# A change to a kernel

A Trainium2 kernel in raw Bass. Each change is traced through the code before it is run; then its result is given, and at the end why.

## The inputs

From the reference program:

~~~python
kernel_name = 'mk_vit_tower_postln_d1_tok_img768_r4_d856a1'
~~~

The reference program's inputs, by name, type and shape:

~~~text
x: float32 [16, 3, 96, 96]
L0_tok_pl_w: float32 [192, 3, 16, 16]
L0_tok_pl_b: float32 [192]
L0_tok_pl_dw: float32 [192, 1, 3, 3]
L0_tok_pl_pw: float32 [192, 192, 1, 1]
L0_tok_pl_pwb: float32 [192]
L0_tok_pg_w1: float32 [192, 768, 1, 1]
L0_tok_pg_b1: float32 [192]
L0_tok_pg_dw: float32 [192, 1, 3, 3]
L0_tok_pg_pw: float32 [192, 192, 1, 1]
L0_tok_pg_pwb: float32 [192]
L0_tok_pg_w2: float32 [192, 192, 1, 1]
L0_tok_pg_b2: float32 [192]
L0_tok_alpha: float32 [1, 192, 1, 1]
L0_tok_f1_dw: float32 [192, 1, 3, 3]
L0_tok_f1_pw: float32 [192, 192, 1, 1]
L0_tok_f1_pwb: float32 [192]
L0_tok_f2_dw: float32 [192, 1, 3, 3]
L0_tok_f2_pw: float32 [192, 192, 1, 1]
L0_tok_f2_pwb: float32 [192]
L0_tok_f3_dw: float32 [192, 1, 3, 3]
L0_tok_f3_pw: float32 [192, 192, 1, 1]
L0_tok_f3_pwb: float32 [192]
L0_tok_ln_g: float32 [192]
L0_tok_ln_b: float32 [192]
L0_tok_cls: float32 [1, 1, 192]
L0_attn_proj_w: float32 [192, 192]
L0_attn_proj_b: float32 [192]
L0_ffn_v_w: float32 [192]
L0_ffn_v_b: float32 []
L0_ffn_gate_w: float32 [192, 8]
L0_ffn_gate_b: float32 [8]
L0_ffn_w1: float32 [8, 192, 768]
L0_ffn_b1: float32 [8, 768]
L0_ffn_w2: float32 [8, 768, 192]
L0_ffn_b2: float32 [8, 192]
L0_ffn_out_w: float32 [2, 192]
L0_ffn_out_b: float32 [192]
L0_ffn_bk_scale: float32 [192]
~~~

## The kernel

This version passes the check below. Parts that the changes do not touch are left out, as marked.

~~~python
from contextlib import ExitStack
import numpy as np
import concourse.bass as bass
from concourse import mybir
F32 = mybir.dt.float32
F32R = mybir.dt.float32r
I32 = mybir.dt.int32
ALU = mybir.AluOpType
ACT = mybir.ActivationFunctionType
AX = mybir.AxisListType
P = 128
B, CIN, PATCH, G = 16, 3, 16, 6
NPX = G * G * B
HPX = NPX // 2
HB = B // 2
D = 192
DB = D - P
KP = CIN * PATCH * PATCH
KT = KP // P
TOK = NPX + B
NT = -(-TOK // P)
LAST = NPX - (NT - 1) * P
SEQ = G * G + 1
E, F = 8, 768
FK = F // P
EPS = 1e-5
K1 = NPX + 1
XW = 2 * P
S = (2 * K1 + E * (P - 1)) // P
NEAR = 2
SPEC = 64 + E + 1
CEN, LGT = D + 1, 2 * D + 1
TW = LGT + E + 1
PE_TAPS = [(-1, 0), (-1, -1), (-1, 1)]
PE_HELPS = [(0, 1), (1, 0), (1, 1), (2, 0), (2, 1)]
TAPS = [(0, 0)] + [(dy, dx) for dy in (-1, 0, 1) for dx in (-1, 0, 1) if (dy, dx) != (0, 0)]
V = {}
# ... lines 38 to 40 left out
    V[_name] = _n
    _n += _w
NVEC = _n
R_TRI, R_ONE, R_THR, R_IOTA, R_VALID = 0, 2 * P, 3 * P, 3 * P + E * E * NT, 3 * P + E * E * NT + S * (E - 1)
R_HOME, R_SPARE = R_VALID + NT * E, R_VALID + NT * E + 2 * NT
R_COL, R_OFF = R_SPARE + S, R_SPARE + S + NEAR * P
R_POW = R_OFF + NT
NROUTE = R_POW + S
def tower(nc, x, vec, rows, had, w1t, plw, pw, projw, cls, ident, layout, route, w1, b1, w2, b2, outw, xd, yd, out):
    with ExitStack() as ctx:
        def sb(name, shape, dt=F32):
            return ctx.enter_context(nc.sbuf_tensor(name, shape, dt))
        def sem(name):
            return ctx.enter_context(nc.semaphore(name))
        ps = ctx.enter_context(nc.psum_tensor("ps", [P, 8, 512], F32))
        psf = ps[:].rearrange("p k n -> p (k n)")
        vecs = sb("vecs", [P, NVEC])
        rowb = sb("rowb", [P, 2 * D + E])
        had_s = sb("had_s", [P, 2, 256])
        w1t_s = sb("w1t_s", [P, 2, CIN * D])
# ... lines 61 to 63 left out
        pw_s = sb("pw_s", [P, 6, 2, D])
        proj_s = sb("proj_s", [P, 2, D])
        projb_s = sb("projb_s", [1, D])
        id_s = sb("id_s", [P, P])
# ... lines 68 to 73 left out
        act_a, act_b = conv[:, 0], conv[:, 1]
        loc = conv[:, 2]
        glob = sb("glob", [P, 2, NPX])
        gate = sb("gate", [P, 8])
# ... lines 78 to 82 left out
        wt = sb("wt", [P, 2, TW])
        wsum = sb("wsum", [P, 2, 2])
        unit = sb("unit", [P, P])
        base = sb("base", [P, D])
        bsum = sb("bsum", [P, 2])
# ... lines 88 to 90 left out
        shared = zc[:, NT - 1, 0:D]
# ... lines 92 to 98 left out
        zero = sb("zero", [P, XW])
# ... lines 100 to 125 left out
        warm = sb("warm", [P, 1])
# ... lines 127 to 150 left out
        d_had, d_vec, d_plw, d_pw, d_misc, d_proj, d_ffn, d_cls, d_rows, d_route, d_w1, d_w2 = [
            sem("ld_" + n) for n in ("had", "vec", "plw", "pw", "misc", "proj", "ffn", "cls", "rows", "route", "w1", "w2")]
# ... lines 153 to 168 left out
        pw_ev = sem("pw_ev")
        gates = sem("gates")
        mixed = sem("mixed")
# ... lines 172 to 175 left out
        zeroed = sem("zeroed")
        attn_mm = sem("attn_mm")
        attn_rdy = sem("attn_rdy")
        tok_mm = sem("tok_mm")
        cen_mm = sem("cen_mm")
        wt_rdy = sem("wt_rdy")
        base_rdy = sem("base_rdy")
        bsum_rdy = sem("bsum_rdy")
        wturn_mm = sem("wturn_mm")
        bturn_mm = sem("bturn_mm")
        xf_rdy = sem("xf_rdy")
        wl_mm = sem("wl_mm")
        wl_rdy = sem("wl_rdy")
# ... lines 189 to 191 left out
        ones_row = sem("ones_row")
# ... lines 193 to 199 left out
        padded = sem("padded")
# ... lines 201 to 224 left out
        fin_rdy = sem("fin_rdy")
        def vcol(name, i=0, rows=slice(0, P)):
            return vecs[rows, V[name] + i:V[name] + i + 1]
        A, LO, HI = slice(0, P), slice(0, DB), slice(DB, P)
# ... lines 229 to 232 left out
        sq_out = arena[:, 0:2 * NT * CEN].rearrange("p (c t n) -> p c t n", c=2, t=NT)
        raw_ps = (psf[:, 512:1024].rearrange("p (t c) -> p t c", t=2)[:, :, D:TW - CEN], ps[:, 5:8, D:TW - CEN])
        wturn_ps = (ps[:, 2, 0:2 * P], ps[LO, 2, 2 * P:])
        bturn_ps = (ps[:, 6, 0:2 * P], ps[LO, 7, 0:2 * P])
        attn_ps = ps[:, 3, 0:D]
        wl_ps = [ps[:, b, 0:2 * (E + 1)].rearrange("p (k e) -> p k e", k=2) for b in (3, 0)]
        v_ps = ps[0:DB, 7, 320:320 + SEQ]
        combt_ps = psf[0:SPEC, 5 * 512:5 * 512 + NT * P]
        rank_ps = ps[:, 2, 0:(NT + 1) * E].rearrange("p (t e) -> p t e", t=NT + 1)
# ... lines 242 to 246 left out
        def load_y(queue, t):
            w = min(P, K1 - t * P)
            row = 1 + 2 * t * P
            queue.dma_start(yg[0:w, t, :, :],
                            yd[row:row + 2 * w, :].rearrange("(p c) d -> p c d", c=2)).then_inc(d_yg[t], 16)
# ... lines 252 to 296 left out
            def link(ins):
                nonlocal n
                ins.then_inc(p_done, 1)
                n += 1
                pool.wait_ge(p_done, n)
# ... lines 302 to 334 left out
        def _(pool):
# ... lines 336 to 358 left out
            nc.gpsimd.memset(zc[:, :, D:D + 1], (D * EPS) ** 0.5).then_inc(padded, 1)
            pool.wait_ge(padded, 4)
            nc.gpsimd.memset(zc[:, NT - 1, 0:D], 0.0).then_inc(padded, 1)
            pool.wait_ge(padded, 5)
            nc.gpsimd.memset(sq[:], 1.0).then_inc(padded, 1)
            pool.wait_ge(padded, 6)
            nc.gpsimd.memset(wt[:, :, D:D + 1], 0.0).then_inc(padded, 1)
            pool.wait_ge(padded, 7)
            nc.gpsimd.memset(wt[DB:DB + 1, 1, D:D + 1], (D * EPS) ** 0.5).then_inc(padded, 1)
            pool.wait_ge(padded, 8)
            nc.gpsimd.memset(sent[:, :, :, D:D + 1], 1.0).then_inc(padded, 1)
            nc.gpsimd.memset(combp[:, :, SPEC - 1:SPEC], 1.0).then_inc(padded, 1)
            pool.wait_ge(d_route, 16)
            nc.gpsimd.tensor_copy(sent[:, :, :, D + 1],
                                  route_s[:, R_HOME:R_HOME + 2 * NT].rearrange("p (c t) -> p c t", c=2)).then_inc(padded, 1)
            def inverse_root(k, grp):
                ts = (slice(0, 2), slice(2, NT))[grp]
                pool.wait_ge(var_rdy, k + 1)
                nc.gpsimd.tensor_tensor(rstd[:, ts], var[:, ts], neghalf[:, ts], ALU.pow).then_inc(rstd_rdy, 1)
            pool.wait_ge(padded, 11)
            pool.wait_ge(pw_ev, 12)
            nc.gpsimd.memset(act_b[DB:DB + 1, 1, :], 1.0).then_inc(ones_row, 1)
            cr = slice(LAST, LAST + B)
            pool.wait_ge(d_rows, 16)
            pool.wait_ge(attn_rdy, 1)
            pool.wait_ge(d_cls, 16)
            pool.wait_ge(ones_row, 1)
            nc.gpsimd.tensor_tensor(base[:], rowb[:, D:2 * D], attn[:], ALU.add).then_inc(base_rdy, 1)
            pool.wait_ge(base_rdy, 1)
            nc.gpsimd.tensor_tensor(shared[cr, :], cls_s[cr, :], attn[cr, :], ALU.add).then_inc(base_rdy, 1)
            pool.wait_ge(base_rdy, 2)
            pool.wait_ge(bsum_rdy, 2)
            nc.gpsimd.tensor_scalar(base[:], base[:], bsum[:, 0:1], None, ALU.subtract).then_inc(base_rdy, 1)
            pool.wait_ge(base_rdy, 3)
            nc.gpsimd.tensor_scalar(shared[:, :], shared[:, :], bsum[:, 1:2], None, ALU.subtract).then_inc(base_rdy, 1)
            pool.wait_ge(base_rdy, 4)
            for k, (c, ts, done) in enumerate(((0, slice(0, 2), 2), (1, slice(0, 2), 4), (0, slice(2, NT), 7),
                                               (1, slice(2, NT), 10))):
                if k:
# ... lines 398 to 400 left out
            pool.wait_ge(d_clear, 16)
            pool.wait_ge(padded, 11)
            pool.wait_ge(copied, 2 * NT)
            pool.wait_ge(slots_rdy, 2)
# ... lines 405 to 422 left out
        def _(act):
# ... lines 424 to 432 left out
            for f in range(2):
                act.dma_start(ow[32 * f:32 * f + B, :], outw[f:f + 1, :].to_broadcast([B, D])).then_inc(d_ffn, 16)
                act.dma_start(bkr[32 * f:32 * f + B, :], bk_row.to_broadcast([B, D])).then_inc(d_ffn, 16)
            act.dma_start(ow[64:64 + E, :], b2).then_inc(d_ffn, 16)
            act.dma_start(ow[SPEC - 1:SPEC, :], rows[0:1, 3 * D + E:4 * D + E]).then_inc(d_ffn, 16)
            act.dma_start(bkr[SPEC - 1:SPEC, :], bk_row).then_inc(d_ffn, 16)
            act.wait_ge(d_vec, 16)
            nc.scalar.activation(gate[:, 0:2], vecs[:, V["alpha"]:V["alpha"] + 2], ACT.Tanh).then_inc(a_done, 1)
            for pt in range(2):
                act.wait_ge(had_mm, pt + 1)
                b = 4 + 2 * pt
                nc.scalar.copy(embed[:, pt:pt + 3:2, D:2 * D],
                               ps[:, b, 0:2 * D].rearrange("p (c n) -> p c n", c=2)).then_inc(had_cp, 1)
                nc.scalar.copy(embed[:, 4 + pt, D:2 * D], ps[:, b + 1, 0:D]).then_inc(had_cp, 1)
            def px(g):
                return slice(g * HPX, (g + 1) * HPX)
            def embed_out(g):
                for t in range(3):
                    act.wait_ge(emb_mm, 3 * g + t + 1)
                    nc.scalar.activation(act_a[:, t, px(g)], ps[:, 4 * g + t, 0:HPX], ACT.Gelu,
                                         bias=vcol("bias1", t)).then_inc(gelu1, 1)
                    act.wait_ge(gelu1, 3 * g + t + 1)
                    middle_tap(g, t, A, V["dw1"])
            def middle_tap(g, t, rows_, taps):
                nc.scalar.activation(act_b[rows_, t, px(g)], act_a[rows_, t, px(g)], ACT.Identity,
                                     scale=vecs[rows_, taps + 9 * t + 4:taps + 9 * t + 5]).then_inc(mid_tap, 1)
            def evacuate(n, bank, dst, rows_, func, bias, scale=1.0):
                act.wait_ge(pw_mm, n)
                nc.scalar.activation(dst, ps[rows_, bank, 0:HPX], func, bias=bias, scale=scale).then_inc(pw_ev, 1)
            def branches(g):
                b, n = 4 * g, 5 * g
                evacuate(n + 1, b + 2, loc[:, 2, px(g)], A, ACT.Gelu, vcol("bias2", 2))
                evacuate(n + 2, b + 1, loc[HI, 1, px(g)], HI, ACT.Gelu, vcol("bias2", 1, HI))
                evacuate(n + 2, b + 1, loc[LO, 1, px(g)], LO, ACT.Identity, vcol("bias2", 1, LO))
                evacuate(n + 3, b, loc[:, 0, px(g)], A, ACT.Identity, vcol("bias2", 0))
                if g == 0:
                    act.wait_ge(gates, 1)
                evacuate(n + 4, b + 2, glob[:, 0, px(g)], A, ACT.Identity, gate[:, 6:7], gate[:, 2:3])
                evacuate(n + 5, b + 3, glob[LO, 1, px(g)], LO, ACT.Identity, gate[LO, 7:8], gate[LO, 3:4])
            def fusion(f, g):
                n, b = 10 + 4 * f + 2 * g, 4 * g
                fn = ACT.Relu if f < 2 else ACT.Identity
                evacuate(n + 1, b, act_a[:, 0, px(g)], A, fn, vcol("fb", 2 * f))
                evacuate(n + 2, b + 1, act_a[LO, 1, px(g)], LO, fn, vcol("fb", 2 * f + 1, LO))
                if f == 0:
                    act.wait_ge(pw_ev, 12 + 2 * g + 2)
                    for t, rows_ in ((0, A), (1, LO)):
                        middle_tap(g, t, rows_, V["dwf"] + 18)
            embed_out(0)
            embed_out(1)
            branches(0)
            branches(1)
            act.wait_ge(attn_mm, 1)
            nc.scalar.copy(attn[:], attn_ps).then_inc(attn_rdy, 1)
            act.wait_ge(wturn_mm, 1)
            nc.scalar.copy(xf[:, 0, 0:2 * P], wturn_ps[0]).then_inc(xf_rdy, 1)
            nc.scalar.copy(xf[LO, 1, 0:2 * P], wturn_ps[1]).then_inc(xf_rdy, 1)
            fusion(0, 0)
            act.wait_ge(wl_mm, 1)
            nc.scalar.copy(wt[:, :, LGT:TW], wl_ps[0]).then_inc(wl_rdy, 1)
            act.wait_ge(base_rdy, 2)
            for k, src in enumerate((base[:], shared)):
                nc.scalar.activation(sq_out[:, k, 0, 0:D], src, ACT.Copy, scale=1.0 / D,
                                     accum_out=bsum[:, k:k + 1]).then_inc(bsum_rdy, 1)
            fusion(0, 1)
            act.wait_ge(bturn_mm, 1)
            nc.scalar.copy(xf[:, 0, 2 * P:], bturn_ps[0]).then_inc(xf_rdy, 1)
            nc.scalar.copy(xf[LO, 1, 2 * P:], bturn_ps[1]).then_inc(xf_rdy, 1)
            fusion(1, 0)
            fusion(1, 1)
            act.wait_ge(wl_mm, 2)
            nc.scalar.copy(s2[:], wl_ps[1][:, 0:1, :].to_broadcast([P, NT, E + 1])).then_inc(wl_rdy, 1)
            act.wait_ge(wl_rdy, 2)
            nc.scalar.copy(s2[LAST:LAST + B, NT - 1, :], wl_ps[1][LAST:LAST + B, 1, :]).then_inc(wl_rdy, 1)
            act.wait_ge(d_route, 16)
            nc.scalar.copy(tri[:], route_s[:, R_TRI:R_TRI + 3 * P].rearrange("p (k m) -> p k m", k=3)).then_inc(tri_rdy, 1)
            scale = D ** -0.5
            act.wait_ge(padded, 11)
            def square(c, t, src, rows_):
                nc.scalar.activation(sq_out[rows_, c, t, :], src, ACT.Square, scale=scale,
                                     accum_out=sq[rows_, c, t:t + 1]).then_inc(sq_rdy, 1)
            for g, tiles in enumerate(groups):
                for t in tiles:
# ... lines 516 to 520 left out
            for c in range(2):
                for t in range(NT):
                    act.wait_ge(root_rdy, 2 if t < 2 else 4)
                    nc.scalar.activation(sent[:, c, t, 0:D], zc[:, t, 0:D], ACT.Copy,
                                         scale=root[:, 1, t:t + 1]).then_inc(copied, 1)
# ... lines 526 to 529 left out
            def take_rows(i):
                act.wait_ge(xg_mm, i + 1)
                if i >= 2:
                    act.wait_ge(p1_mm, i - 1)
                nc.scalar.copy(xs[:, i % 2, :], xg_ps).then_inc(xs_rdy, 1)
            def first_gelu(i):
                act.wait_ge(p1_mm, i + 1)
                if i >= 2:
                    act.wait_ge(p2_mm, i - 1)
                nc.scalar.activation(hT[:, i % 2, :], p1_ps[i % 2], ACT.Gelu_apprx_tanh).then_inc(hT_rdy, 1)
# ... lines 540 to 558 left out
        def _(dve):
            n = 0
            def own(ins):
                nonlocal n
                n += 1
                ins.then_inc(v_done, 1)
                return n
            def link(ins):
                dve.wait_ge(v_done, own(ins))
            nc.vector.memset(zero[:], 0.0).then_inc(zeroed, 1)
            nc.vector.memset(ones[:], 1.0).then_inc(zeroed, 1)
            nc.vector.memset(unit[:], 0.0).then_inc(unit_rdy, 1)
            dve.wait_ge(unit_rdy, 1)
            nc.vector.memset(unit[DB:DB + 1, :], 1.0).then_inc(unit_rdy, 1)
            link(nc.vector.memset(mv[:], 0.0))
            dve.wait_ge(d_vec, 16)
            dve.wait_ge(a_done, 1)
            link(nc.vector.tensor_scalar(gate[:, 2:4], gate[:, 0:2], 1.0, 0.5, ALU.add, ALU.mult))
            link(nc.vector.tensor_scalar(gate[:, 0:2], gate[:, 2:4], -1.0, 1.0, ALU.mult, ALU.add))
            nc.vector.tensor_tensor(gate[:, 6:8], gate[:, 2:4], vecs[:, V["b_w2"]:V["b_w2"] + 2],
                                    ALU.mult).then_inc(gates, 1)
            def depthwise(src, dst, taps, tiles, help_at=None, mid=None):
                mark = {}
                def rect(buf, g, t, rows_, dy, dx, sy, sx):
                    y0, y1, x0, x1 = max(0, -dy), G - max(0, dy), max(0, -dx), G - max(0, dx)
                    v = buf[rows_, t, g * HPX:(g + 1) * HPX].rearrange("p (y x) -> p y x", y=G)
                    return v[:, y0 + sy:y1 + sy, (x0 + sx) * HB:(x1 + sx) * HB]
                mine = [tp for tp in TAPS if (help_at is None or tp not in PE_TAPS) and (mid is None or tp != (0, 0))]
                for m, (dy, dx) in enumerate(mine):
                    tap = (dy + 1) * 3 + dx + 1
                    for k, (g, t, rows_) in enumerate(tiles):
                        o, a = rect(dst, g, t, rows_, dy, dx, 0, 0), rect(src, g, t, rows_, dy, dx, dy, dx)
                        w = vecs[rows_, taps + 9 * t + tap:taps + 9 * t + tap + 1]
                        if m == 0 and mid is None:
                            ins = nc.vector.tensor_scalar(o, a, w, None, ALU.mult)
                        else:
                            if m == 0:
                                dve.wait_ge(mid_tap, mid + k + 1)
                            else:
                                dve.wait_ge(v_done, mark[k])
                            ins = nc.vector.scalar_tensor_tensor(out=o, in0=a, scalar=w, in1=o, op0=ALU.mult,
                                                                 op1=ALU.add)
                        if help_at is None and m == len(mine) - 1:
                            ins.then_inc(dw_done, 1)
                        else:
                            mark[k] = own(ins)
                if help_at is not None:
                    for k, (g, t, rows_) in enumerate(tiles):
                        dve.wait_ge(tap_mm, help_at + k + 1)
                        dve.wait_ge(v_done, mark[k])
                        c = slice(g * HPX + G * HB, (g + 1) * HPX)
                        nc.vector.tensor_tensor(dst[rows_, t, c], ps[rows_, 4 * g + 2 + t, G * HB:HPX],
                                                dst[rows_, t, c], ALU.add).then_inc(dw_done, 1)
            two = [(0, A), (1, LO)]
            def token_weights():
                last = pw_s[:, 5]
                gain = rowb[:, 0:D].unsqueeze(1).to_broadcast([P, 2, D])
                dve.wait_ge(d_pw, 16)
                dve.wait_ge(d_rows, 16)
                link(nc.vector.tensor_reduce(wsum[:, 0, :], last, AX.X, ALU.add))
                link(nc.vector.tensor_scalar(wsum[:, 0, :], wsum[:, 0, :], 1.0 / D, None, ALU.mult))
                link(nc.vector.tensor_tensor(wt[:, :, 0:D], last, wsum[:, 0, :].unsqueeze(2).to_broadcast([P, 2, D]),
                                             ALU.subtract))
                link(nc.vector.tensor_tensor(wt[:, :, CEN:LGT], wt[:, :, 0:D], gain, ALU.mult))
                link(nc.vector.tensor_reduce(wsum[:, 1, :], wt[:, :, CEN:LGT], AX.X, ALU.add))
                link(nc.vector.tensor_scalar(wsum[:, 1, :], wsum[:, 1, :], 1.0 / D, None, ALU.mult))
                nc.vector.tensor_tensor(wt[:, :, CEN:LGT], wt[:, :, CEN:LGT],
                                        wsum[:, 1, :].unsqueeze(2).to_broadcast([P, 2, D]), ALU.subtract).then_inc(wt_rdy, 1)
            at = 0
            for tiles in ([(0, 0, A)], [(0, 1, A)], [(0, 2, A), (1, 0, A)], [(1, 1, A), (1, 2, A)]):
                depthwise(act_a, act_b, V["dw1"], tiles, mid=at)
                at += len(tiles)
            for f in range(3):
                for g in range(2):
                    c = slice(g * HPX, (g + 1) * HPX)
                    if f == 0:
                        if g == 0:
                            token_weights()
                        dve.wait_ge(pw_ev, 6 * g + 6)
                        for t, rows_ in two:
                            nc.vector.scalar_tensor_tensor(out=act_a[rows_, t, c], in0=loc[rows_, t, c],
                                                           scalar=gate[rows_, t:t + 1], in1=glob[rows_, t, c],
                                                           op0=ALU.mult, op1=ALU.add).then_inc(mixed, 1)
                        dve.wait_ge(mixed, 2 * g + 2)
                    else:
                        dve.wait_ge(pw_ev, 12 + 4 * (f - 1) + 2 * g + 2)
                    if f == 2:
                        for t, rows_ in two:
                            nc.vector.tensor_tensor(glob[rows_, t, c], act_a[rows_, t, c], loc[rows_, t, c],
                                                    ALU.add).then_inc(mixed, 1)
                        dve.wait_ge(mixed, 4 + 2 * g + 2)
                    src, dst = (act_a, act_a, glob)[f], act_b
                    depthwise(src, dst, V["dwf"] + 18 * f, [(g, t, r) for t, r in two],
                              2 * PE_HELPS.index((f, g)) if (f, g) in PE_HELPS else None,
                              6 + 2 * g if f == 1 else None)
            def norm_stats(src, tiles):
                for t, rows_ in tiles:
                    own(nc.vector.bn_stats(stats[rows_, t, :], src(t, rows_)))
                dve.wait_ge(v_done, n)
                for t, rows_ in tiles:
                    own(nc.vector.bn_aggr(mv[rows_, t, :], stats[rows_, t, :]))
                dve.wait_ge(v_done, n)
                ts = slice(tiles[0][0], tiles[-1][0] + 1)
                nc.vector.tensor_scalar(var[:, ts], mv[:, ts, 1], EPS, None, ALU.add).then_inc(var_rdy, 1)
            full = [(t, A) for t in range(NT)]
            dve.wait_ge(base_rdy, 4)
            for k, tiles in enumerate(groups):
                dve.wait_ge(root_rdy, 2 * k + 1)
# ... lines 667 to 671 left out
            def per_token(c):
                return root[:, c, :].unsqueeze(2).to_broadcast([P, NT, E + 1])
# ... lines 674 to 741 left out
            def stage_w1(i):
                expert = words[i // (S // 2)] >> (3 * (i % (S // 2))) & (E - 1)
                if i >= 2:
                    dve.wait_ge(p1_mm, i - 1)
                nc.vector.tensor_copy(w1_cur[:, i % 2, :],
                                      w1_flat[:, bass.ds(expert * (2 * F), 2 * F)]).then_inc(w1_cur_rdy, 1)
# ... lines 748 to 787 left out
            def zt_src(t, r):
                return zt[r, t, :]
            q = NT - 1
            token_rows = full[:q] + [(q, slice(0, TOK - q * P))]
            def combine(tiles):
                for t, r in tiles:
                    dve.wait_ge(d_yg[t], 16 if t < q else 32)
                    for c in range(2):
                        dve.wait_ge(v_done, n)
                        own(nc.vector.scalar_tensor_tensor(out=zt[r, t, :], in0=yg[r, t, c, :],
                                                           scalar=wslot[r, c, t:t + 1], in1=zt[r, t, :],
                                                           op0=ALU.mult, op1=ALU.add))
                dve.wait_ge(v_done, n)
            def last_norm(tiles, k):
                dve.wait_ge(rstd_rdy, k)
                for t, r in tiles:
                    nc.vector.tensor_scalar(zt[r, t, :], zt[r, t, :], mv[r, t, 0:1], rstd[r, t:t + 1],
                                            ALU.subtract, ALU.mult).then_inc(fin_rdy, 1)
# ... lines 806 to 816 left out
        def _(pe):
# ... lines 818 to 829 left out
            def embed_half(g):
                for m in range(3):
                    for k in range(KT):
                        if m == 0:
                            pe.wait_ge(d_x[2 * g + k // (KT // 2)], 16)
                        if m == 1 and k == 0 and g == 0:
                            pe.wait_ge(had_cp, 4)
                        last = mm(ps[:, 4 * g + m, 0:HPX], embed[:, k, m * P:(m + 1) * P],
                                  x_s[:, k, g * HPX:(g + 1) * HPX], start=(k == 0), stop=(k == KT - 1))
                    last.then_inc(emb_mm, 1)
            def pointwise(conv_, src, g, bank, ka_tile, m, orows):
                c = slice(g * HPX, (g + 1) * HPX)
                mm(ps[orows, bank, 0:HPX], pw_s[:, conv_, 0, m], src[:, ka_tile, c], start=True, stop=False)
                mm(ps[orows, bank, 0:HPX], pw_s[:, conv_, 1, m], src[:, 1, c],
                   start=False, stop=True).then_inc(pw_mm, 1)
            MA, MB = slice(0, P), slice(P, D)
            def branches(g):
                b = 4 * g
                pe.wait_ge(dw_done, 3 * g + 3)
                c = slice(g * HPX, (g + 1) * HPX)
                mm(ps[:, b + 2, 0:HPX], pw_s[:, 1, 1, MA], act_b[:, 2, c], start=True, stop=False)
                mm(ps[:, b + 2, 0:HPX], pw_s[:, 1, 0, DB:D], act_b[:, 1, c], start=False, stop=True).then_inc(pw_mm, 1)
                mm(ps[HI, b + 1, 0:HPX], pw_s[:, 1, 1, MB], act_b[:, 2, c], start=True, stop=False, skip_group_check=True)
                mm(ps[LO, b + 1, 0:HPX], pw_s[:, 0, 0, MB], act_b[:, 0, c], start=True, stop=False, skip_group_check=True)
                mm(ps[:, b + 1, 0:HPX], pw_s[:].rearrange("p v k d -> p (v k d)")[:, D + P:2 * D + DB], act_b[:, 1, c],
                   start=False, stop=True, skip_group_check=True).then_inc(pw_mm, 1)
                pointwise(0, act_b, g, b, 0, MA, A)
                pe.wait_ge(pw_ev, 6 * g + 3)
                pointwise(2, loc, g, b + 2, 2, MA, A)
                pointwise(2, loc, g, b + 3, 2, MB, LO)
            def fusion(f, g):
                b = 4 * g
                src = act_b
                pe.wait_ge(dw_done, 6 + 4 * f + 2 * g + 2)
                pointwise(3 + f, src, g, b, 0, MA, A)
                pointwise(3 + f, src, g, b + 1, 0, MB, LO)
            def taps(f, g):
                if f == 0:
                    pe.wait_ge(mixed, 2 * g + 2)
                elif f == 1:
                    pe.wait_ge(pw_ev, 12 + 2 * g + 2)
                else:
                    pe.wait_ge(mixed, 4 + 2 * g + 2)
                pe.wait_ge(diag_rdy, 6 * (f + 1))
                for t, rows_ in ((0, A), (1, LO)):
                    tap_sums((act_a, act_a, glob)[f], g, t, rows_, diag[:, f, t], 4 * g + 2 + t)
            def tap_sums(src, g, t, rows_, mats, bank):
                v = src[rows_, t, g * HPX:(g + 1) * HPX].rearrange("p (y x) -> p y x", y=G)
                o = ps[rows_, bank, 0:HPX].rearrange("p (y x) -> p y x", y=G)
                for m, (dy, dx) in enumerate(PE_TAPS):
                    x0, x1 = max(0, -dx), G - max(0, dx)
                    last = mm(o[:, 1:G, x0 * HB:x1 * HB], mats[rows_, m, 0:rows_.stop],
                              v[:, 0:G - 1, (x0 + dx) * HB:(x1 + dx) * HB],
                              start=(m == 0), stop=(m == len(PE_TAPS) - 1))
                last.then_inc(tap_mm, 1)
            pe.wait_ge(d_plw, 16)
            embed_half(0)
            embed_half(1)
            pe.wait_ge(d_pw, 16)
            branches(0)
            branches(1)
            pe.wait_ge(d_proj, 32)
            pe.wait_ge(zeroed, 1)
            pe.wait_ge(unit_rdy, 2)
            mm(attn_ps, zero[:, 0:P], proj_s[:, 0, :], start=True, stop=False)
            mm(attn_ps, unit[:], proj_s[:, 1, :], start=False, stop=True).then_inc(attn_mm, 1)
            pe.wait_ge(wt_rdy, 1)
            for k in range(2):
                nc.tensor.transpose(wturn_ps[0][:, k * P:(k + 1) * P], wt[:, k, CEN:CEN + P], id_s[:])
                last = nc.tensor.transpose(wturn_ps[1][:, k * P:(k + 1) * P], wt[:, k, CEN + P:LGT], id_s[:])
            last.then_inc(wturn_mm, 1)
            pe.wait_ge(ones_row, 1)
            def gate_products(h):
                gw = V["gate_w"]
                for k in range(2):
                    c = slice((2 * h + k) * P, (2 * h + k + 1) * P)
                    mm(wl_ps[h][:, k, :], xf[:, 0, c], vecs[:, gw:gw + E + 1], start=True, stop=False)
                    last = mm(wl_ps[h][:, k, :], xf[:, 1, c], vecs[:, gw + E + 1:gw + 2 * E + 2],
                              start=False, stop=True)
                last.then_inc(wl_mm, 1)
            fusion(0, 0)
            taps(0, 1)
            pe.wait_ge(padded, 3)
            pe.wait_ge(attn_rdy, 1)
            pe.wait_ge(xf_rdy, 2)
            gate_products(0)
            fusion(0, 1)
            pe.wait_ge(wl_rdy, 1)
            taps(1, 0)
            pe.wait_ge(base_rdy, 4)
            for k, src in enumerate((base, shared)):
                nc.tensor.transpose(bturn_ps[0][:, k * P:(k + 1) * P], src[:, 0:P], id_s[:])
                last = nc.tensor.transpose(bturn_ps[1][:, k * P:(k + 1) * P], src[:, P:D], id_s[:])
            last.then_inc(bturn_mm, 1)
            fusion(1, 0)
            pe.wait_ge(xf_rdy, 4)
            taps(1, 1)
            pe.wait_ge(pw_ev, 18)
            gate_products(1)
            fusion(1, 1)
            def token_rows(tiles, part):
                for t in tiles:
                    c = slice(t * P, min((t + 1) * P, NPX))
                    o, done = (cen_ps[t], cen_mm) if part.start == 0 else (tok_ps[t], tok_mm)
                    mm(o[tok_rows[t]], act_b[:, 0, c], wt[:, 0, part], start=True, stop=False)
                    mm(o[tok_rows[t]], act_b[:, 1, c], wt[:, 1, part], start=False, stop=True).then_inc(done, 1)
            for g in range(2):
                taps(2, g)
                if g == 0:
                    pe.wait_ge(wl_rdy, 3)
                pe.wait_ge(dw_done, 6 + 4 * 2 + 2 * g + 2)
                if g == 1:
# ... lines 942 to 960 left out
            def pick_rows(i):
                pe.wait_ge(near_rdy, (i + 1) * NT)
                if i:
                    pe.wait_ge(xs_rdy, i)
                for c in range(2):
                    for t in range(NT):
                        last = mm(xg_ps[:, c * P:(c + 1) * P], ht[:, t, c * P:(c + 1) * P], oh[:, i, t, :],
                                  start=(t == 0), stop=(t == NT - 1))
                last.then_inc(xg_mm, 1)
# ... lines 970 to 979 left out
            def turn_rows(i):
                for k, (a, b) in enumerate(pieces):
                    if a == i:
                        pe.wait_ge(d_xg[k], 16)
                if i:
                    pe.wait_ge(xs_rdy, i)
                nc.tensor.transpose(xg_ps[:, 0:P], xg[:, i, 0:P], id_s[:])
                nc.tensor.transpose(xg_ps[:, P:], xg[:, i, P:], id_s[:]).then_inc(xg_mm, 1)
            def first_product(i):
                pe.wait_ge(xs_rdy, i + 1)
                pe.wait_ge(w1_cur_rdy, i + 1)
                if i >= 2:
                    pe.wait_ge(hT_rdy, i - 1)
                for c in range(FK):
                    for k in range(2):
                        last = mm(p1_ps[i % 2][:, c * P:(c + 1) * P],
                                  w1_cur[:, i % 2, k * F + c * P:k * F + (c + 1) * P],
                                  xs[:, i % 2, k * P:(k + 1) * P], start=(k == 0), stop=(k == 1))
                last.then_inc(p1_mm, 1)
            def second_product(i):
                expert = words[i // (S // 2)] >> (3 * (i % (S // 2))) & (E - 1)
                if i == 0:
                    pe.wait_ge(combt_rdy, 1)
                pe.wait_ge(hT_rdy, i + 1)
                if i >= 2:
                    pe.wait_ge(y_rdy, i - 1)
                for k in range(FK):
                    last = mm(y_ps[i % 2], hT[:, i % 2, k * P:(k + 1) * P],
                              w2_flat[:, bass.ds(expert * (FK * D) + k * D, D)], start=(k == 0), stop=(k == FK - 1))
                last.then_inc(p2_mm, 1)
# ... lines 1010 to 1030 left out
def haar_matrix():
    k = np.arange(256)[:, None]
    px = np.arange(256)[None, :]
    r, c = px // 16, px % 16
    s = np.zeros((256, 256), np.int64)
    for lv in range(4):
        band = (k >> (2 * (3 - lv))) & 3
        s += (band >> 1) * ((c >> lv) & 1) + (band & 1) * ((r >> lv) & 1)
    return np.where(s % 2, -0.0625, 0.0625).astype(np.float32)
def kernel(**inputs):
# ... lines 1041 to 1045 left out
    def parts(v):
        v = v.reshape(D, -1)
        o = np.zeros((P, 2, v.shape[1]), f32)
        o[:, 0] = v[:P]
        o[:DB, 1] = v[P:]
        return o
    def three(a, g):
        a, g = a.reshape(D, -1), g.reshape(D, -1)
        return np.stack([a[:P], np.concatenate([a[P:], g[P:]]), g[:P]], 1)
    vec = np.zeros((P, NVEC), f32)
    def put(name, v):
        v = v.reshape(P, -1)
        vec[:, V[name]:V[name] + v.shape[1]] = v
# ... lines 1059 to 1116 left out
    args = {k: nc.dram_tensor("in_" + k, v.shape, mybir.dt.from_np(v.dtype), kind="ExternalInput").ap()
            for k, v in arrays.items()}
    out = nc.dram_tensor("out_tokens", (TOK, D), F32, kind="ExternalOutput").ap()
    xd = nc.dram_tensor("slot_rows", (S * P, XW), F32, kind="Internal").ap()
    yd = nc.dram_tensor("slot_results", (1 + 2 * K1 + S * P, D), F32, kind="Internal").ap()
# ... lines 1122 to 1124 left out
    px = got[:NPX].reshape(2, G * G, HB, D).transpose(0, 2, 1, 3).reshape(B, G * G, D)
    return np.concatenate([got[NPX:][:, None], px], axis=1)
~~~

## The check

Each version is built for the chip and then run in the instruction-level simulator with its race detector on. The run must end, and the outputs must be finite and agree with the reference within bounds. A version can fail by a data race, a semaphore race, a deadlock, NaN or inf, wrong values, a read of memory that it has not written, or a refusal by the build. The simulator fills memory that was never written with NaN and refuses most reads of bytes that still belong to an earlier tile.

## Change 1, to the kernel above

~~~diff
--- before.py
+++ after.py
@@ -179,6 +179,10 @@
         tok_mm = sem("tok_mm")
         cen_mm = sem("cen_mm")
         wt_rdy = sem("wt_rdy")
+        w_mean = sem("w_mean")
+        w_cen = sem("w_cen")
+        w_gain = sem("w_gain")
+        summed = sem("summed")
         base_rdy = sem("base_rdy")
         bsum_rdy = sem("bsum_rdy")
         wturn_mm = sem("wturn_mm")
@@ -233,9 +237,10 @@
         sq_out = arena[:, 0:2 * NT * CEN].rearrange("p (c t n) -> p c t n", c=2, t=NT)
         raw_ps = (psf[:, 512:1024].rearrange("p (t c) -> p t c", t=2)[:, :, D:TW - CEN], ps[:, 5:8, D:TW - CEN])
         wturn_ps = (ps[:, 2, 0:2 * P], ps[LO, 2, 2 * P:])
-        bturn_ps = (ps[:, 6, 0:2 * P], ps[LO, 7, 0:2 * P])
+        bturn_ps = (ps[:, 3, 0:2 * P], ps[LO, 3, 2 * P:])
+        spare_w = w1t_s[:].rearrange("p k c -> p (k c)")[:, NT * D:(NT + 1) * D]
         attn_ps = ps[:, 3, 0:D]
-        wl_ps = [ps[:, b, 0:2 * (E + 1)].rearrange("p (k e) -> p k e", k=2) for b in (3, 0)]
+        wl_ps = [ps[:, b, 0:2 * (E + 1)].rearrange("p (k e) -> p k e", k=2) for b in (4, 5)]
         v_ps = ps[0:DB, 7, 320:320 + SEQ]
         combt_ps = psf[0:SPEC, 5 * 512:5 * 512 + NT * P]
         rank_ps = ps[:, 2, 0:(NT + 1) * E].rearrange("p (t e) -> p t e", t=NT + 1)
@@ -375,14 +380,14 @@
                 ts = (slice(0, 2), slice(2, NT))[grp]
                 pool.wait_ge(var_rdy, k + 1)
                 nc.gpsimd.tensor_tensor(rstd[:, ts], var[:, ts], neghalf[:, ts], ALU.pow).then_inc(rstd_rdy, 1)
-            pool.wait_ge(padded, 11)
-            pool.wait_ge(pw_ev, 12)
-            nc.gpsimd.memset(act_b[DB:DB + 1, 1, :], 1.0).then_inc(ones_row, 1)
             cr = slice(LAST, LAST + B)
             pool.wait_ge(d_rows, 16)
+            pool.wait_ge(w_cen, 2)
+            nc.gpsimd.tensor_tensor(wt[:, :, CEN:LGT], wt[:, :, 0:D],
+                                    rowb[:, 0:D].unsqueeze(1).to_broadcast([P, 2, D]), ALU.mult).then_inc(w_gain, 1)
             pool.wait_ge(attn_rdy, 1)
             pool.wait_ge(d_cls, 16)
-            pool.wait_ge(ones_row, 1)
+            pool.wait_ge(padded, 11)
             nc.gpsimd.tensor_tensor(base[:], rowb[:, D:2 * D], attn[:], ALU.add).then_inc(base_rdy, 1)
             pool.wait_ge(base_rdy, 1)
             nc.gpsimd.tensor_tensor(shared[cr, :], cls_s[cr, :], attn[cr, :], ALU.add).then_inc(base_rdy, 1)
@@ -391,6 +396,16 @@
             nc.gpsimd.tensor_scalar(base[:], base[:], bsum[:, 0:1], None, ALU.subtract).then_inc(base_rdy, 1)
             pool.wait_ge(base_rdy, 3)
             nc.gpsimd.tensor_scalar(shared[:, :], shared[:, :], bsum[:, 1:2], None, ALU.subtract).then_inc(base_rdy, 1)
+            pool.wait_ge(padded, 11)
+            pool.wait_ge(base_rdy, 4)
+            pool.wait_ge(pw_ev, 12)
+            nc.gpsimd.memset(act_b[DB:DB + 1, 1, :], 1.0).then_inc(ones_row, 1)
+            pool.wait_ge(ones_row, 1)
+            pool.wait_ge(pw_ev, 18)
+            c = slice(0, HPX)
+            for t, rows_ in ((0, A), (1, LO)):
+                nc.gpsimd.tensor_tensor(glob[rows_, t, c], act_a[rows_, t, c], loc[rows_, t, c],
+                                        ALU.add).then_inc(summed, 1)
             pool.wait_ge(base_rdy, 4)
             for k, (c, ts, done) in enumerate(((0, slice(0, 2), 2), (1, slice(0, 2), 4), (0, slice(2, NT), 7),
                                                (1, slice(2, NT), 10))):
@@ -446,15 +461,28 @@
                 nc.scalar.copy(embed[:, 4 + pt, D:2 * D], ps[:, b + 1, 0:D]).then_inc(had_cp, 1)
             def px(g):
                 return slice(g * HPX, (g + 1) * HPX)
+            def centre(k, src, dst, step):
+                nc.scalar.activation(spare_w, src, ACT.Copy, scale=-1.0 / D,
+                                     accum_out=wsum[:, step, k:k + 1]).then_inc(w_mean, 1)
+                act.wait_ge(w_mean, 2 * step + k + 1)
+                return nc.scalar.activation(dst, src, ACT.Identity, bias=wsum[:, step, k:k + 1])
             def embed_out(g):
                 for t in range(3):
+                    if (g, t) == (1, 0):
+                        act.wait_ge(d_pw, 16)
+                        for k in range(2):
+                            centre(k, pw_s[:, 5, k], wt[:, k, 0:D], 0).then_inc(w_cen, 1)
+                    if (g, t) == (1, 1):
+                        act.wait_ge(w_gain, 1)
+                        for k in range(2):
+                            centre(k, wt[:, k, CEN:LGT], wt[:, k, CEN:LGT], 1).then_inc(wt_rdy, 1)
                     act.wait_ge(emb_mm, 3 * g + t + 1)
                     nc.scalar.activation(act_a[:, t, px(g)], ps[:, 4 * g + t, 0:HPX], ACT.Gelu,
                                          bias=vcol("bias1", t)).then_inc(gelu1, 1)
                     act.wait_ge(gelu1, 3 * g + t + 1)
                     middle_tap(g, t, A, V["dw1"])
-            def middle_tap(g, t, rows_, taps):
-                nc.scalar.activation(act_b[rows_, t, px(g)], act_a[rows_, t, px(g)], ACT.Identity,
+            def middle_tap(g, t, rows_, taps, src=act_a):
+                nc.scalar.activation(act_b[rows_, t, px(g)], src[rows_, t, px(g)], ACT.Identity,
                                      scale=vecs[rows_, taps + 9 * t + 4:taps + 9 * t + 5]).then_inc(mid_tap, 1)
             def evacuate(n, bank, dst, rows_, func, bias, scale=1.0):
                 act.wait_ge(pw_mm, n)
@@ -480,30 +508,40 @@
                         middle_tap(g, t, rows_, V["dwf"] + 18)
             embed_out(0)
             embed_out(1)
-            branches(0)
-            branches(1)
             act.wait_ge(attn_mm, 1)
             nc.scalar.copy(attn[:], attn_ps).then_inc(attn_rdy, 1)
+            branches(0)
+            act.wait_ge(base_rdy, 2)
+            for k, src in enumerate((base[:], shared)):
+                if k:
+                    act.wait_ge(bsum_rdy, k)
+                nc.scalar.activation(spare_w, src, ACT.Copy, scale=1.0 / D,
+                                     accum_out=bsum[:, k:k + 1]).then_inc(bsum_rdy, 1)
+            branches(1)
             act.wait_ge(wturn_mm, 1)
             nc.scalar.copy(xf[:, 0, 0:2 * P], wturn_ps[0]).then_inc(xf_rdy, 1)
             nc.scalar.copy(xf[LO, 1, 0:2 * P], wturn_ps[1]).then_inc(xf_rdy, 1)
-            fusion(0, 0)
-            act.wait_ge(wl_mm, 1)
-            nc.scalar.copy(wt[:, :, LGT:TW], wl_ps[0]).then_inc(wl_rdy, 1)
-            act.wait_ge(base_rdy, 2)
-            for k, src in enumerate((base[:], shared)):
-                nc.scalar.activation(sq_out[:, k, 0, 0:D], src, ACT.Copy, scale=1.0 / D,
-                                     accum_out=bsum[:, k:k + 1]).then_inc(bsum_rdy, 1)
-            fusion(0, 1)
+            act.wait_ge(mixed, 4)
+            for t, rows_ in ((0, A), (1, LO)):
+                middle_tap(1, t, rows_, V["dwf"])
             act.wait_ge(bturn_mm, 1)
             nc.scalar.copy(xf[:, 0, 2 * P:], bturn_ps[0]).then_inc(xf_rdy, 1)
             nc.scalar.copy(xf[LO, 1, 2 * P:], bturn_ps[1]).then_inc(xf_rdy, 1)
-            fusion(1, 0)
-            fusion(1, 1)
+            act.wait_ge(wl_mm, 1)
+            nc.scalar.copy(wt[:, :, LGT:TW], wl_ps[0]).then_inc(wl_rdy, 1)
+            fusion(0, 0)
             act.wait_ge(wl_mm, 2)
             nc.scalar.copy(s2[:], wl_ps[1][:, 0:1, :].to_broadcast([P, NT, E + 1])).then_inc(wl_rdy, 1)
             act.wait_ge(wl_rdy, 2)
             nc.scalar.copy(s2[LAST:LAST + B, NT - 1, :], wl_ps[1][LAST:LAST + B, 1, :]).then_inc(wl_rdy, 1)
+            fusion(0, 1)
+            fusion(1, 0)
+            act.wait_ge(summed, 2)
+            for t, rows_ in ((0, A), (1, LO)):
+                middle_tap(0, t, rows_, V["dwf"] + 36, glob)
+            fusion(1, 1)
+            act.wait_ge(zeroed, 1)
+            nc.scalar.activation(warm[:], zero[:, 0:1], ACT.Exp)
             act.wait_ge(d_route, 16)
             nc.scalar.copy(tri[:], route_s[:, R_TRI:R_TRI + 3 * P].rearrange("p (k m) -> p k m", k=3)).then_inc(tri_rdy, 1)
             scale = D ** -0.5
@@ -577,7 +615,7 @@
             link(nc.vector.tensor_scalar(gate[:, 0:2], gate[:, 2:4], -1.0, 1.0, ALU.mult, ALU.add))
             nc.vector.tensor_tensor(gate[:, 6:8], gate[:, 2:4], vecs[:, V["b_w2"]:V["b_w2"] + 2],
                                     ALU.mult).then_inc(gates, 1)
-            def depthwise(src, dst, taps, tiles, help_at=None, mid=None):
+            def depthwise(src, dst, taps, tiles, help_at=None, mid=None, between=None):
                 mark = {}
                 def rect(buf, g, t, rows_, dy, dx, sy, sx):
                     y0, y1, x0, x1 = max(0, -dy), G - max(0, dy), max(0, -dx), G - max(0, dx)
@@ -585,6 +623,8 @@
                     return v[:, y0 + sy:y1 + sy, (x0 + sx) * HB:(x1 + sx) * HB]
                 mine = [tp for tp in TAPS if (help_at is None or tp not in PE_TAPS) and (mid is None or tp != (0, 0))]
                 for m, (dy, dx) in enumerate(mine):
+                    if between is not None and m == 7:
+                        between()
                     tap = (dy + 1) * 3 + dx + 1
                     for k, (g, t, rows_) in enumerate(tiles):
                         o, a = rect(dst, g, t, rows_, dy, dx, 0, 0), rect(src, g, t, rows_, dy, dx, dy, dx)
@@ -610,20 +650,13 @@
                         nc.vector.tensor_tensor(dst[rows_, t, c], ps[rows_, 4 * g + 2 + t, G * HB:HPX],
                                                 dst[rows_, t, c], ALU.add).then_inc(dw_done, 1)
             two = [(0, A), (1, LO)]
-            def token_weights():
-                last = pw_s[:, 5]
-                gain = rowb[:, 0:D].unsqueeze(1).to_broadcast([P, 2, D])
-                dve.wait_ge(d_pw, 16)
-                dve.wait_ge(d_rows, 16)
-                link(nc.vector.tensor_reduce(wsum[:, 0, :], last, AX.X, ALU.add))
-                link(nc.vector.tensor_scalar(wsum[:, 0, :], wsum[:, 0, :], 1.0 / D, None, ALU.mult))
-                link(nc.vector.tensor_tensor(wt[:, :, 0:D], last, wsum[:, 0, :].unsqueeze(2).to_broadcast([P, 2, D]),
-                                             ALU.subtract))
-                link(nc.vector.tensor_tensor(wt[:, :, CEN:LGT], wt[:, :, 0:D], gain, ALU.mult))
-                link(nc.vector.tensor_reduce(wsum[:, 1, :], wt[:, :, CEN:LGT], AX.X, ALU.add))
-                link(nc.vector.tensor_scalar(wsum[:, 1, :], wsum[:, 1, :], 1.0 / D, None, ALU.mult))
-                nc.vector.tensor_tensor(wt[:, :, CEN:LGT], wt[:, :, CEN:LGT],
-                                        wsum[:, 1, :].unsqueeze(2).to_broadcast([P, 2, D]), ALU.subtract).then_inc(wt_rdy, 1)
+            def mix(g):
+                c = slice(g * HPX, (g + 1) * HPX)
+                dve.wait_ge(pw_ev, 6 * g + 6)
+                for t, rows_ in two:
+                    nc.vector.scalar_tensor_tensor(out=act_a[rows_, t, c], in0=loc[rows_, t, c],
+                                                   scalar=gate[rows_, t:t + 1], in1=glob[rows_, t, c],
+                                                   op0=ALU.mult, op1=ALU.add).then_inc(mixed, 1)
             at = 0
             for tiles in ([(0, 0, A)], [(0, 1, A)], [(0, 2, A), (1, 0, A)], [(1, 1, A), (1, 2, A)]):
                 depthwise(act_a, act_b, V["dw1"], tiles, mid=at)
@@ -633,24 +666,22 @@
                     c = slice(g * HPX, (g + 1) * HPX)
                     if f == 0:
                         if g == 0:
-                            token_weights()
-                        dve.wait_ge(pw_ev, 6 * g + 6)
-                        for t, rows_ in two:
-                            nc.vector.scalar_tensor_tensor(out=act_a[rows_, t, c], in0=loc[rows_, t, c],
-                                                           scalar=gate[rows_, t:t + 1], in1=glob[rows_, t, c],
-                                                           op0=ALU.mult, op1=ALU.add).then_inc(mixed, 1)
-                        dve.wait_ge(mixed, 2 * g + 2)
+                            mix(0)
+                            dve.wait_ge(mixed, 2)
                     else:
                         dve.wait_ge(pw_ev, 12 + 4 * (f - 1) + 2 * g + 2)
-                    if f == 2:
+                    if (f, g) == (2, 1):
                         for t, rows_ in two:
                             nc.vector.tensor_tensor(glob[rows_, t, c], act_a[rows_, t, c], loc[rows_, t, c],
                                                     ALU.add).then_inc(mixed, 1)
-                        dve.wait_ge(mixed, 4 + 2 * g + 2)
+                        dve.wait_ge(mixed, 6)
+                    elif f == 2:
+                        dve.wait_ge(summed, 2)
                     src, dst = (act_a, act_a, glob)[f], act_b
                     depthwise(src, dst, V["dwf"] + 18 * f, [(g, t, r) for t, r in two],
                               2 * PE_HELPS.index((f, g)) if (f, g) in PE_HELPS else None,
-                              6 + 2 * g if f == 1 else None)
+                              {(0, 1): 6, (1, 0): 8, (1, 1): 10, (2, 0): 12}.get((f, g)),
+                              (lambda: mix(1)) if (f, g) == (0, 0) else None)
             def norm_stats(src, tiles):
                 for t, rows_ in tiles:
                     own(nc.vector.bn_stats(stats[rows_, t, :], src(t, rows_)))
@@ -868,8 +899,10 @@
                     pe.wait_ge(mixed, 2 * g + 2)
                 elif f == 1:
                     pe.wait_ge(pw_ev, 12 + 2 * g + 2)
+                elif g == 0:
+                    pe.wait_ge(summed, 2)
                 else:
-                    pe.wait_ge(mixed, 4 + 2 * g + 2)
+                    pe.wait_ge(mixed, 6)
                 pe.wait_ge(diag_rdy, 6 * (f + 1))
                 for t, rows_ in ((0, A), (1, LO)):
                     tap_sums((act_a, act_a, glob)[f], g, t, rows_, diag[:, f, t], 4 * g + 2 + t)
@@ -885,20 +918,26 @@
             pe.wait_ge(d_plw, 16)
             embed_half(0)
             embed_half(1)
-            pe.wait_ge(d_pw, 16)
-            branches(0)
-            branches(1)
             pe.wait_ge(d_proj, 32)
             pe.wait_ge(zeroed, 1)
             pe.wait_ge(unit_rdy, 2)
             mm(attn_ps, zero[:, 0:P], proj_s[:, 0, :], start=True, stop=False)
             mm(attn_ps, unit[:], proj_s[:, 1, :], start=False, stop=True).then_inc(attn_mm, 1)
-            pe.wait_ge(wt_rdy, 1)
+            pe.wait_ge(d_pw, 16)
+            pe.wait_ge(attn_rdy, 1)
+            branches(0)
+            branches(1)
+            pe.wait_ge(wt_rdy, 2)
+            pe.wait_ge(pw_ev, 6)
             for k in range(2):
                 nc.tensor.transpose(wturn_ps[0][:, k * P:(k + 1) * P], wt[:, k, CEN:CEN + P], id_s[:])
                 last = nc.tensor.transpose(wturn_ps[1][:, k * P:(k + 1) * P], wt[:, k, CEN + P:LGT], id_s[:])
             last.then_inc(wturn_mm, 1)
-            pe.wait_ge(ones_row, 1)
+            pe.wait_ge(base_rdy, 4)
+            for k, src in enumerate((base, shared)):
+                nc.tensor.transpose(bturn_ps[0][:, k * P:(k + 1) * P], src[:, 0:P], id_s[:])
+                last = nc.tensor.transpose(bturn_ps[1][:, k * P:(k + 1) * P], src[:, P:D], id_s[:])
+            last.then_inc(bturn_mm, 1)
             def gate_products(h):
                 gw = V["gate_w"]
                 for k in range(2):
@@ -907,25 +946,19 @@
                     last = mm(wl_ps[h][:, k, :], xf[:, 1, c], vecs[:, gw + E + 1:gw + 2 * E + 2],
                               start=False, stop=True)
                 last.then_inc(wl_mm, 1)
+            pe.wait_ge(padded, 3)
+            pe.wait_ge(xf_rdy, 2)
+            gate_products(0)
+            pe.wait_ge(ones_row, 1)
             fusion(0, 0)
             taps(0, 1)
-            pe.wait_ge(padded, 3)
-            pe.wait_ge(attn_rdy, 1)
-            pe.wait_ge(xf_rdy, 2)
-            gate_products(0)
+            pe.wait_ge(xf_rdy, 4)
+            gate_products(1)
+            pe.wait_ge(wl_rdy, 3)
             fusion(0, 1)
-            pe.wait_ge(wl_rdy, 1)
             taps(1, 0)
-            pe.wait_ge(base_rdy, 4)
-            for k, src in enumerate((base, shared)):
-                nc.tensor.transpose(bturn_ps[0][:, k * P:(k + 1) * P], src[:, 0:P], id_s[:])
-                last = nc.tensor.transpose(bturn_ps[1][:, k * P:(k + 1) * P], src[:, P:D], id_s[:])
-            last.then_inc(bturn_mm, 1)
             fusion(1, 0)
-            pe.wait_ge(xf_rdy, 4)
             taps(1, 1)
-            pe.wait_ge(pw_ev, 18)
-            gate_products(1)
             fusion(1, 1)
             def token_rows(tiles, part):
                 for t in tiles:
~~~

### Trace

1. Hunks in order.
 - New semaphores `w_mean`, `w_cen`, `w_gain`, `summed`.
 - `bturn_ps` moves from banks 6/7 to bank 3, `wl_ps` from banks 3/0 to 4/5. `spare_w` is a slice of `w1t_s`.
 - Pool gains the gain multiply and the `glob` sum for half 0; the `ones_row` memset moves later.
 - ACT gains `centre`, a `src` argument on `middle_tap`, a new order and an Exp warm-up. The attention copy moves ahead of `branches(0)`.
 - DVE loses `token_weights`, gains `mix` and `between`, and its `mid` bases change.
 - PE hoists the attention product, the `bturn_ps` transposes and the gate products; `taps(2, 0)` waits on `summed`.

2. Is `spare_w` in bounds and free? TOK = 592, so NT = 5, and columns 960:1152 of a 2·576 = 1152 row are exact. The weights there feed the early product behind `had_mm`; ACT waits on `had_mm` 2 and on `emb_mm` before its first write. Successive dumps are separated: `w_mean` 1 to 4 are each waited, and the `bsum` pair has `act.wait_ge(bsum_rdy, k)`. Other aliases of `w1t_s` are in left-out lines.

3. Does the weight chain keep its values and order? For step 0, k = 0, 1: the Copy with scale -1/D accumulates minus the mean into `wsum[:, 0, k]`, ACT waits `w_mean` 1, 2, and Identity adds it as bias. `w_cen` reaches 2; Pool waits for 2 and `d_rows`, multiplies, and raises `w_gain`. ACT at (1,1) waits for that and centres `CEN:LGT` in place, with `w_mean` 3, 4 waited between read and write. `wt_rdy` reaches 2, and PE waits for 2. Pool's earlier memsets of `wt` touch only column D, disjoint from 0:D and from CEN on. Both GpSimd inputs are SBUF, not PSUM, so GpSimd can read them.

4. Can that chain deadlock? ACT at (1,1) needs Pool past `padded` and `d_route`; no printed Pool wait before the multiply needs anything later from ACT. PE waits `attn_rdy` before `branches(0)`; ACT gives it after `embed_out(1)`, which needs only `emb_mm` and `w_gain`. Then ACT waits `base_rdy` 2 after `branches(0)`; Pool needs `attn_rdy`, `d_cls` and `padded` 11, all independent of `branches(1)`. The DMA issue order on sync is left out, so it is not judged.

5. Does `mix(1)` inside the first depthwise block itself? For (0,0) there is no help and no `mid`, so nine taps run and m = 7 occurs. It waits `pw_ev` 12, given by ACT `branches(1)`; that needs `pw_mm` 10, hence `dw_done` 6 from the earlier depthwise, and `base_rdy` 2. No wait returns to this depthwise. ACT's later `mixed` 4 is then met, and the last tap raises `dw_done` to 8.

6. The removed `mixed` 4 wait on DVE for (0,1): what now orders `mix(1)` before the taps reading `act_a`? VectorE order alone is no guarantee of a read after a write, as the Trainium skill's VectorE page warns. The taps wait `mid_tap` 7 and 8 at m = 0, and ACT raises those only after `act.wait_ge(mixed, 4)`. The order is carried through ACT.

7. Count `mid_tap` along ACT: embedding 1–6, `middle_tap(1, ...)` 7–8, `fusion(0,0)` 9–10, `fusion(0,1)` 11–12, the `glob` taps 13–14. DVE bases 6, 8, 10, 12 give waits 7/8, 9/10, 11/12, 13/14. All match. The overwritten `act_b` halves were consumed first: half 1 behind `pw_ev` 12, and half 0 behind ACT's own waits on the `fusion(1,0)` products.

8. PSUM bank 3: attention product, then copy, `attn_rdy`, then `branches(0)` writes bank 3. PE waits `pw_ev` 6, which is that bank's evacuation, before `bturn_ps`. Bank 2 is evacuated as `pw_ev` 5, so `wturn_ps` is also behind it. `taps(1, 0)` rewrites banks 2 and 3 after `xf_rdy` 4, which covers both turned copies.

9. Bank 4 for `gate_products(0)`: evacuations of half 1 count 7 (bank 6), 8 and 9 (bank 5), 10 (bank 4), 11 and 12. PE's explicit wait in `branches(1)` stops at 9. Does anything cover 10? PE waits `xf_rdy` 2, raised by ACT copies issued after all of `branches(1)`. The Trainium skill's TensorE page calls ACT strict FIFO, and a completion count like `pw_ev` over one engine rests on the same order. The bank 4 read is finished before those copies complete. This is the thinnest link.

10. Bank 5 for `gate_products(1)` follows `xf_rdy` 4 and evacuations 8 and 9. PE waits `wl_rdy` 3 before `fusion(0, 1)` rewrites banks 4 and 5; that covers the `wt` and both `s2` copies. ACT reaches those copies after `fusion(0,0)`, whose products PE issues before `gate_products(1)`. `xf_rdy` 4 precedes that on ACT, waiting on `wturn_mm`, `mixed` 4 and `bturn_mm`. No cycle. The two k groups sharing a bank run one after the other, so the second start harms no open sum.

11. Tap banks: `taps(0, 1)` uses banks 6 and 7 after `mixed` 4, hence `pw_ev` 12. `taps(1, 1)` reuses them after `dw_done` 12 (DVE's read for (0,1) was 10). `taps(2, 0)` uses banks 2 and 3, read for (1,0) by `dw_done` 12.

12. Pool's sum: it waits `pw_ev` 18, which is `fusion(1,0)` (13–14, 15–16, 17–18). It writes `glob` half 0, last read by `mix(0)`. DVE, PE and ACT all wait `summed` 2. No later ACT evacuation writes that half of `act_a`. The removed PE wait on `pw_ev` 18 is regained through `summed`.

13. `ones_row`: the memset now follows `base_rdy` 4 and `pw_ev` 12, and PE waits for it before `fusion(0, 0)`. ACT and DVE writes of tile 1 after it use rows LO, which stop at 63, so partition 64 survives. `gate_products(0)` now precedes `ones_row`, but it reads `xf`, prepared under `padded` 3, not `act_b`.

14. Other lost waits: DVE's `d_rows` and `d_pw`. DVE later waits `base_rdy` 4, after Pool's `d_rows`; PE waits `d_pw` itself. The Exp reads `zero` behind `zeroed` 1 and writes only `warm`.

15. Weighing: no step left an open fault in the printed lines. The riskiest new access is `gate_products(0)` into bank 4, closed by `pe.wait_ge(xf_rdy, 2)` through ACT order. The left-out aliases and DMA order remain as the residual risk. The forecast is that the version should pass.

Verdict before the run: it passes the check (chance of passing: 80 in 100).

### Result

The version passed the check. It also gave the right result on a Trainium2 chip.

## Why change 1 passed

A near version failed with a data race:

~~~text
RaceCondition: Serialization hazard (Pool instruction with Q7 core 4 writing SBUF partitions 64-79 then Pool instruction with Q7 core 0 writing SBUF partitions 64-79): the earlier instruction is Pool instruction #46 and engine Pool is only synchronized with Pool instructions through #45 when the current instruction issues; two Q7 cores both reading, or both writing, the same 16 SBUF partitions at the same time can corrupt data and hang the Pool engine (seen on trn2 hardware). Make the Pool engine wait for the earlier instruction's completion before it issues the current one.
Earlier instruction:
[cut]
~~~

From that version to this one:

~~~diff
--- before.py
+++ after.py
@@ -398,4 +398,5 @@
             nc.gpsimd.tensor_scalar(shared[:, :], shared[:, :], bsum[:, 1:2], None, ALU.subtract).then_inc(base_rdy, 1)
             pool.wait_ge(padded, 11)
+            pool.wait_ge(base_rdy, 4)
             pool.wait_ge(pw_ev, 12)
             nc.gpsimd.memset(act_b[DB:DB + 1, 1, :], 1.0).then_inc(ones_row, 1)
~~~

The riskiest place is the moved Pool memset. `nc.gpsimd.memset(act_b[DB:DB + 1, 1, :], 1.0)` starts at partition 64, so core 0 serves that row. The preceding Pool instruction, `nc.gpsimd.tensor_scalar(shared[:, :], ...)`, starts at partition 0 and covers 128 partitions, so core 4 serves 64-79. The buffers differ, but the 16 partitions are the same.

The rule comes from the message: two Q7 cores must not both write one group of 16 partitions at once. The Trainium skill's GPSIMD page supplies the reason: consecutive Pool instructions are no barrier between cores.

The near version lacked only `pool.wait_ge(base_rdy, 4)`. Its remaining waits, `padded` 11 and `pw_ev` 12, say nothing about the subtraction raising `base_rdy` to 4. The message names core 4 then core 0 on 64-79 and Pool synchronized through #45 only. Its instruction text is cut, but the two versions differ in this wait alone, and `base_rdy` 4 is raised by the subtraction on `shared`, so this is the pair. The later `base_rdy` wait comes after the memset, too late.

On the other side, `pool.wait_ge(ones_row, 1)` separates the memset from the `glob` sum, whose first part starts at 0 over 128 partitions. In the earlier kernel the memset stood between `padded` 11 and the `ones_row` wait before the `base` addition.

Other orders hold too: `mixed` 4 reaches DVE through `mid_tap`, and `xf_rdy` 2 follows the bank 4 evacuation.

The trace in hindsight. The forecast was right. No step's conclusion proves false, but two details, in steps 4 and 10, are inexact. Step 4 says `embed_out(1)` needs only `emb_mm` and `w_gain`, yet it also waits `d_pw` 16. Step 10 says ACT reaches the `wt` and `s2` copies after `fusion(0, 0)`, which holds for the two `s2` copies only: the `wt` copy stands before `fusion(0, 0)`. Neither makes a cycle. Steps 6, 9 and 10 closed real risks: `mid_tap` 7/8 behind `mixed` 4, bank 4's evacuation 10 behind `xf_rdy` 2, and `wl_rdy` 3 before `fusion(0, 1)`.

Step 13 noted that the memset follows `base_rdy` 4, but used it only for sequence and for the survival of partition 64. The core overlap with the subtraction on `shared` was never tested, nor was the role of `ones_row` before the `glob` sum. So the near version's hazard was missed.

Steps 2 and 4 rested partly on left-out lines, the other aliases of `w1t_s` and the DMA order; the pass shows no fault there in the simulated run.

To carry over. When a Pool instruction starting at partition 64 is moved beside one starting at 0, check that Pool waits for the earlier one's completion before issue, on both sides of the move, even if the two touch different buffers.
